# A change to a kernel

A Trainium2 kernel in Tile. Each change is traced through the code before it is run; then its result is given, and at the end why.

## The inputs

The reference program's inputs, by name, type and shape:

~~~text
L0_attn_x: float32 [8, 1024, 256]
L0_attn_w_qkv: float32 [768, 256]
L0_attn_w_proj: float32 [256, 256]
L0_attn_b_proj: float32 [256]
L0_ffn_gate_w: float32 [16, 256]
L0_ffn_gate_b: float32 [16]
L0_ffn_We1: float32 [16, 256, 128]
L0_ffn_be1: float32 [16, 128]
L0_ffn_We2: float32 [16, 128, 256]
L0_ffn_be2: float32 [16, 256]
L0_ffn_We3: float32 [16, 256, 128]
L0_ffn_be3: float32 [16, 128]
L0_ffn_ws1: float32 [256, 256]
L0_ffn_bs1: float32 [256]
L0_ffn_ws2: float32 [256, 256]
L0_ffn_bs2: float32 [256]
L0_ffn_ws3: float32 [256, 256]
L0_ffn_bs3: float32 [256]
~~~

## The kernel

This version passes the check below. Parts that the changes do not touch are left out, as marked.

~~~python
from contextlib import ExitStack
from functools import partial
import concourse.bass as bass
import concourse.tile as tile
from concourse import mybir
from concourse.ap import dram_disjoint_views
from concourse.masks import make_identity
from concourse._compat import with_exitstack
F32 = mybir.dt.float32
I32 = mybir.dt.int32
BF16 = mybir.dt.bfloat16
U32 = mybir.dt.uint32
AF = mybir.ActivationFunctionType
ALU = mybir.AluOpType
AX = mybir.AxisListType
PSUM = bass.MemoryType.PSUM
P = 128
BIG = 3.0e38
LN_EPS = 1e-5
ATTN_EPS = 1.1920928955078125e-07
@with_exitstack
def macaron_kernel(
# ... lines 23 to 39 left out
):
    nc = tc.nc
    B, N, D = x.shape
    E = wexp.shape[1]
    WROW = wexp.shape[2]
    HD = 16
    H = D // HD
    NT = N // P
    NC = D // P
    NS = ws1.shape[1] // P
    TB = 512
    TPB = TB // P
    NB = N // TB
    NG = 4
    EPG = E // NG
    T = B * N
    K = 2
    RB = 256
    NR = RB // P
    CAP = T + P
    DR = D + 8
    SKIP = 1 << 24
    HT = TPB
    VL = 8
    N1 = ((T - N) * K - E * (RB - 1)) // RB // VL * VL
    N2 = -(-((K * T - E) // P + E - NR * N1) // VL) * VL
    NBLK = N1 + N2 // NR
    NBH = -(-max(N1, N2 + 1) // VL) * VL
    MB = T // P
    USUAL = (K * T) // RB + E // NR // 2 + 1
    GC = P // HT
    const = ctx.enter_context(tc.tile_pool(name="const", bufs=1))
    wp = ctx.enter_context(tc.tile_pool(name="weights", bufs=1))
    xpool = ctx.enter_context(tc.tile_pool(name="xres", bufs=4))
    big = ctx.enter_context(tc.tile_pool(name="big", bufs=3))
    mid = ctx.enter_context(tc.tile_pool(name="mid", bufs=3))
    rp = ctx.enter_context(tc.tile_pool(name="route", bufs=1))
    ps_h = ctx.enter_context(tc.tile_pool(name="ps_h", bufs=2, space=PSUM))
    ps_y = ctx.enter_context(tc.tile_pool(name="ps_y", bufs=2, space=PSUM))
    ps_m = ctx.enter_context(tc.tile_pool(name="ps_m", bufs=2, space=PSUM))
# ... lines 80 to 85 left out
    ys_v = ys_d.rearrange("(k b p j) d -> k b p j d", k=K, b=B, p=P)
    xk_d = [tc.dram_tile([P, NT, D], F32, name=f"xk_{b}") for b in range(B)]
    xt_d = [tc.dram_tile([NB, P, NC, TB], F32, name=f"xt_{b}") for b in range(B)]
    def load_x(b, src, pieces=1):
        xt = xpool.tile([P, NT, D], F32, tag="x", name=f"x_{b}")
        n = NT // pieces
        for i in range(pieces):
            nc.sync.dma_start(
                out=xt[:, i * n : (i + 1) * n, :], in_=src[:, i * n : (i + 1) * n, :]
            )
        return xt
    xs = {0: load_x(0, x_v[0], 4)}
    ws1_sb = wp.tile([P, NC, NS * P], F32, name="ws1_sb")
    ws3_sb = wp.tile([P, NC, NS * P], F32, name="ws3_sb")
    ws2_sb = wp.tile([P, NS, D], F32, name="ws2_sb")
    nc.sync.dma_start(out=ws1_sb[:], in_=ws1.rearrange("(c p) i -> p c i", p=P))
    nc.sync.dma_start(out=ws3_sb[:], in_=ws3.rearrange("(c p) i -> p c i", p=P))
    gwT = wp.tile([P, NC, GC], F32, name="gwT")
    nc.vector.memset(gwT[:], 0.0)
    nc.sync.dma_start(out=gwT[:, :, 0:E], in_=gate_wT.rearrange("(c p) e -> p c e", p=P))
    bc = const.tile([P, 2 * NS], F32, name="bc")
    nc.sync.dma_start(out=bc[:], in_=bcol)
    nc.sync.dma_start(out=ws2_sb[:], in_=ws2.rearrange("(s p) d -> p s d", p=P))
    xs[1] = load_x(1, x_v[1], 2)
    gb = const.tile([P, E], F32, name="gb")
    nc.sync.dma_start(out=gb[:], in_=gate_b.partition_broadcast(P))
    hb2 = const.tile([P, D], F32, name="hb2")
    nc.sync.dma_start(out=hb2[:], in_=bs2.partition_broadcast(P))
    nc.vector.tensor_scalar(hb2[:], hb2[:], 0.5, None, ALU.mult)
    bpj = const.tile([P, D], F32, name="bpj")
    nc.sync.dma_start(out=bpj[:], in_=b_proj.partition_broadcast(P))
    wall = wp.tile([P, E, WROW], F32, name="wall")
    wqk_sb = wp.tile([P, NC, 2 * D], F32, name="wqk_sb")
    wv_sb = wp.tile([P, NC, D], F32, name="wv_sb")
    wproj_sb = wp.tile([P, NC, D], F32, name="wproj_sb")
    def load_late_weights():
        for g in range(4):
            es = slice(g * E // 4, (g + 1) * E // 4)
            nc.sync.dma_start(out=wall[:, es, :], in_=wexp[:, es, :])
        nc.sync.dma_start(out=wqk_sb[:], in_=w_qkT.rearrange("(c p) f -> p c f", p=P))
        nc.sync.dma_start(out=wv_sb[:], in_=w_v.rearrange("(c p) f -> p c f", p=P))
        nc.sync.dma_start(out=wproj_sb[:], in_=w_projT.rearrange("(c p) f -> p c f", p=P))
    ident = const.tile([P, P], F32, name="ident")
    make_identity(nc, ident[:])
    eps_ln = const.tile([P, 1], F32, name="eps_ln")
    nc.gpsimd.memset(eps_ln[:], LN_EPS)
    early = rp.tile([P, 1], F32, tag="rstd", name="early", bufs=2)
    nc.scalar.activation(early[:], eps_ln[:], AF.Sqrt)
    def ramp(n, first, step, name):
        t = const.tile([P, n], F32, name=name)
        nc.gpsimd.iota(
            t[:], pattern=[[step, n]], base=first, channel_multiplier=0,
            allow_small_or_imprecise_dtypes=True,
        )
        return t
# ... lines 141 to 144 left out
    before = const.tile([P, NG, NG], F32, name="before")
# ... lines 146 to 150 left out
    headmask = const.tile([P, P // HD, HD], F32, name="headmask")
# ... lines 152 to 160 left out
    mask2d = headmask.rearrange("p h d -> p (h d)")
    ones = const.tile([P, P], F32, name="ones")
    nc.gpsimd.memset(ones[:], 1.0)
    ones_c = const.tile([P, P], BF16, name="ones_c")
    nc.gpsimd.memset(ones_c[:], 1.0)
    nlow = const.tile([P, P], BF16, name="nlow")
# ... lines 167 to 169 left out
        base=0, channel_multiplier=1,
    )
    scanm = const.tile([P, E, NT], F32, name="scanm")
    nc.gpsimd.memset(scanm[:], 1.0)
    nc.gpsimd.memset(scanm[:, :, 0:1], 0.0)
    def half(tag, shape, name, dtype=F32):
        bufs = {"xn": 8, "xnT": 6, "k": 2}[tag]
        return big.tile(shape, dtype, tag=tag, name=name, bufs=bufs)
    def layernorm(xt, name, res, width, parts=1):
        n = NT // parts
        for part in range(parts):
            mv = rp.tile([P, n, 2], F32, tag="mv", name=f"mv_{name}_{part}", bufs=2)
            for t in range(n):
                st = rp.tile([P, 6], F32, tag="st", name=f"st_{name}_{part}_{t}", bufs=4)
                nc.vector.bn_stats(out=st[:], in_=xt[:, part * n + t, :])
                nc.vector.bn_aggr(out=mv[:, t, :], in_=st[:])
                if t % 2:
                    yield
            rstd = rp.tile([P, n], F32, tag="rstd", name=f"rstd_{name}_{part}", bufs=2)
            nc.scalar.activation(rstd[:], mv[:, :, 1], AF.Sqrt, bias=eps_ln[:])
            nc.vector.reciprocal(rstd[:], rstd[:])
            nmr = rp.tile([P, n], F32, tag="nmr", name=f"nmr_{name}_{part}", bufs=2)
            nc.vector.scalar_tensor_tensor(
                nmr[:], mv[:, :, 0], -1.0, rstd[:], ALU.mult, ALU.mult
            )
            for i in range(n):
                h, t = divmod(part * n + i, HT)
                if t == 0:
                    res.append(half("xn", [P, HT, width], f"xn_{name}_{h}"))
                nc.scalar.activation(
                    res[h][:, t, 0:D], xt[:, part * n + i, :], AF.Identity,
                    bias=nmr[:, i : i + 1], scale=rstd[:, i : i + 1],
                )
                if t == HT - 1:
                    yield
    def transposed(xns, name, res):
        for nb, xn in enumerate(xns):
            xnT = half("xnT", [P, NC, TB], f"xnT_{name}_{nb}")
            for c in range(NC):
                pt = ps_m.tile([P, TPB, P], F32, tag="m", name=f"pt_{name}_{nb}_{c}")
                for t in range(TPB):
                    nc.tensor.transpose(
                        pt[:, t, :], xn[:, t, c * P : (c + 1) * P], ident[:]
                    )
                nc.scalar.copy(xnT[:, c, :], pt.rearrange("p t n -> p (t n)"))
            res.append(xnT)
            yield
    def tile_of(halves, c, j):
        return halves[j // HT][:, c, (j % HT) * P : (j % HT + 1) * P]
    def pick_first_max(vals, n, name, oh):
        mx = rp.tile([P, NT], F32, tag="mx", name=f"mx_{name}")
# ... lines 221 to 231 left out
    def new_base(which):
        base = rp.tile([P, E], F32, tag="base", name=f"base_{which}", bufs=2)
        nc.gpsimd.tensor_copy(base[:], eoff[:])
        return base
    def route(base, which, b, xns, xnT, fine=False):
        name = f"{which}_{b}"
        pgT = ps_m.tile([P, NB, P], F32, tag="m", name=f"pgT_{name}")
        for nb in range(NB):
# ... lines 240 to 246 left out
        gT = mid.tile([P, NB, P], F32, tag="hb", name=f"gT_{name}", bufs=2)
        nc.scalar.copy(gT[:], pgT[:])
        yield
        pgs = ps_m.tile([P, NT, GC], F32, tag="m", name=f"pg_{name}")
        for nb in range(NB):
# ... lines 252 to 256 left out
        sm = rp.tile([P, NT], F32, tag="sm", name=f"sm_{name}")
        pr = rp.tile([P, NT, E], F32, tag="pr", name=f"pr_{name}")
# ... lines 259 to 263 left out
        nc.vector.tensor_reduce(sm[:], pr[:], axis=AX.X, op=ALU.add)
# ... lines 265 to 269 left out
        sc = rp.tile([P, NT, E], F32, tag="sc", name=f"sc_{name}")
# ... lines 271 to 273 left out
        pairs = sc.rearrange("p j (q two) -> p (j q) two", two=2)
        npair = NT * E // 2
        hi = rp.tile([P, npair], F32, tag="hi", name=f"hi_{name}")
        lo = rp.tile([P, npair], F32, tag="lo", name=f"lo_{name}")
# ... lines 278 to 281 left out
        gs = rp.tile([P, NT, NG], F32, tag="gs", name=f"gs_{name}")
        g2 = rp.tile([P, NT * NG], F32, tag="g2", name=f"g2_{name}")
        l2 = rp.tile([P, NT * NG], F32, tag="l2", name=f"l2_{name}")
# ... lines 285 to 291 left out
        cg = rp.tile([P, NT, NG, NG], F32, tag="cum", name=f"cg_{name}")
# ... lines 293 to 299 left out
        won = rp.tile([P, NT, NG], F32, tag="won", name=f"won_{name}")
        lost = rp.tile([P, NT, NG], F32, tag="lost", name=f"lost_{name}")
# ... lines 302 to 314 left out
        oh = rp.tile([P, NT, K, E], F32, tag="oh", name=f"oh_{name}")
        rest = rp.tile([P, NT, E], F32, tag="sel", name=f"rest_{name}")
# ... lines 317 to 320 left out
        sel = rp.tile([P, E, NT], BF16, tag="sel", name=f"sel_{name}")
        cum = rp.tile([P, E, NT], BF16, tag="cum", name=f"cum_{name}")
# ... lines 323 to 331 left out
        pr_ = ps_m.tile([P, E * NT + E], F32, tag="m", name=f"prk_{name}")
# ... lines 333 to 344 left out
        tmp2 = rp.tile([P, NT, K, E], F32, tag="tmp", name=f"tmpw_{name}")
# ... lines 346 to 348 left out
        cw = rp.tile([P, NT, K], F32, tag="cw", name=f"cw_{name}", bufs=2)
        nc.vector.tensor_reduce(cw[:], tmp2[:], axis=AX.X, op=ALU.add)
        rk = rp.tile([P, E, NT], F32, tag="sc", name=f"rk_{name}")
# ... lines 352 to 356 left out
        tmp = rp.tile([P, NT, K, E], F32, tag="tmp", name=f"tmp_{name}")
# ... lines 358 to 362 left out
        row = rp.tile([P, NT, K], F32, tag="row", name=f"row_{name}")
        nc.vector.tensor_reduce(row[:], tmp[:], axis=AX.X, op=ALU.add)
        rowi = rp.tile([P, NT, K], I32, tag="rowi", name=f"rowi_{name}", bufs=2)
# ... lines 366 to 393 left out
    def counts(base, name, unit):
        cnt = rp.tile([1, E], F32, tag="cnt", name=f"cnt_{name}", bufs=2)
        nc.vector.tensor_tensor(cnt[:], base[0:1, :], eoff[0:1, :], ALU.subtract)
        nc.vector.tensor_scalar(cnt[:], cnt[:], 1.0 / unit, None, ALU.mult)
        return cnt
    def whole(cnt, name, op):
        more = half("xn", [1, E, MB], f"more_{name}")
        nc.vector.tensor_tensor(
            more[:], cnt[:].unsqueeze(2).to_broadcast([1, E, MB]),
            iblk[0:1, 0:MB].unsqueeze(1).to_broadcast([1, E, MB]), op,
        )
        nblk = rp.tile([1, E], F32, tag="nb", name=f"nb_{name}")
        nc.vector.tensor_reduce(nblk[:], more[:], axis=AX.X, op=ALU.add)
        return nblk
    def listed(nblk, off, name, res, unit):
        end = rp.tile([1, E], F32, tag="end", name=f"end_{name}")
        nc.vector.tensor_tensor_scan(end[:], ones[0:1, 0:E], nblk[:], 0.0, ALU.mult, ALU.add)
        after = half("xn", [1, NBH, E], f"after_{name}", BF16)
# ... lines 412 to 420 left out
        if off is not None:
            step = rp.tile([1, E], F32, tag="step", name=f"step_{name}")
# ... lines 423 to 441 left out
        rmap = rp.tile([1, NBH], I32, tag="rmap", name=f"rmap_{name}", bufs=2)
        nc.vector.tensor_copy(rmap[:], rv)
        nc.vector.tensor_scalar(ev, ev, float(E - 1), None, ALU.min)
        emap = rp.tile([1, NBH], I32, tag="emap", name=f"emap_{name}", bufs=2)
# ... lines 446 to 448 left out
    def first_map(base, which):
        name = f"{which}a"
        cnt = counts(base, name, RB)
        nc.vector.tensor_scalar(cnt[:], cnt[:], -1.0, None, ALU.add)
        nblk = whole(cnt, name, ALU.is_ge)
        maps = []
        for _ in listed(nblk, None, name, maps, RB):
            pass
        end = rp.tile([1, E], F32, tag="done", name=f"done_{name}", bufs=2)
        nc.vector.tensor_tensor_scan(end[:], ones[0:1, 0:E], nblk[:], 0.0, ALU.mult, ALU.add)
        nc.vector.tensor_tensor(end[:], end[:], nblk[:], ALU.subtract)
        nc.vector.tensor_scalar(end[:], end[:], -1.0, float(N1), ALU.mult, ALU.add)
        nc.vector.tensor_scalar(end[:], end[:], 0.0, None, ALU.max)
        nc.vector.tensor_tensor(end[:], end[:], nblk[:], ALU.min)
        nc.vector.tensor_scalar(end[:], end[:], float(NR), None, ALU.mult)
        fill = half("xn", [P, DR], f"fill_{which}")
        nc.gpsimd.memset(fill[:], 0.0)
        nc.gpsimd.memset(fill[:, D : D + 1], float(SKIP))
        return maps, end, fill
    def second_map(base, which, maps, done):
        name = f"{which}b"
        last = rp.tile([1, E], I32, tag="last", name=f"last_{which}")
        nc.vector.tensor_copy(last[:], base[0:1, :])
        nblk = whole(counts(base, name, P), name, ALU.is_gt)
        nc.vector.tensor_tensor(nblk[:], nblk[:], done[:], ALU.subtract)
        yield last
        yield from listed(nblk, done, name, maps, P)
# ... lines 476 to 490 left out
        for _ in range(7):
# ... lines 492 to 494 left out
        last = next(other)
        yield
        fills = fill_up(last, fill)
        live = True
# ... lines 499 to 504 left out
    def blocks(maps, which, steps, between):
        ENG = mybir.EngineType
        W2 = 2 * NC * P + 2
        evals, rvals = {}, {}
        xg, b2c, wc, at, xgT, hh = {}, {}, {}, {}, {}, {}
# ... lines 510 to 527 left out
        def begins(i):
            return i % VL == 0 if i < N1 else (i - N1) % (VL // NR) == 0
        def rows(i):
            xg[i] = mid.tile([P, NR, DR], F32, tag="u1", name=f"xg_{which}_{i}", bufs=4)
# ... lines 532 to 542 left out
        def bias(i):
            if i < N1:
                b2c[i] = mid.tile([P, 1, D], F32, tag="b2c", name=f"b2c_{which}_{i}", bufs=4)
            else:
                b2c[i] = half("xn", [P, NR, D], f"b2c_{which}_{i}")
            for s, e in enumerate(evals[i]):
                nc.sync.dma_start(
                    out=b2c[i][:, s, :], in_=be2[bass.ds(e, 1), :].to_broadcast([P, D])
                )
        def weights(i):
            if i < N1:
                wc[i] = big.tile([P, 1, W2], F32, tag="wc", name=f"wc_{which}_{i}", bufs=3)
            else:
                wc[i] = half("xn", [P, NR, W2], f"wc_{which}_{i}")
            for s, e in enumerate(evals[i]):
                copy = nc.scalar.copy if s else nc.vector.tensor_copy
                copy(wc[i][:, s : s + 1, :], wall[:, bass.ds(e, 1), 0:W2])
        def transpose(i):
            pt = ps_m.tile([P, NC, RB], F32, tag="m", name=f"pxg_{which}_{i}")
            for s in range(NR):
                for c in range(NC):
                    nc.tensor.transpose(
                        pt[:, c, s * P : (s + 1) * P], xg[i][:, s, c * P : (c + 1) * P],
                        ident[:],
                    )
            xgT[i] = mid.tile([P, NC, RB], F32, tag="u2", name=f"xgT_{which}_{i}", bufs=3)
            nc.scalar.copy(xgT[i][:], pt[:])
            at[i] = mid.tile([P, NR, 2], F32, tag="at", name=f"at_{which}_{i}", bufs=6)
            nc.vector.tensor_copy(at[i][:, :, 0:1].bitcast(I32), xg[i][:, :, D : D + 1])
            nc.vector.tensor_copy(at[i][:, :, 1:2], xg[i][:, :, D + 1 : D + 2])
            xg.pop(i)
        def first(i):
            p1 = ps_h.tile([P, RB], F32, tag="p1", name=f"q1_{which}_{i}")
            p3 = ps_h.tile([P, RB], F32, tag="p3", name=f"q3_{which}_{i}")
# ... lines 577 to 586 left out
            h = mid.tile([P, RB], F32, tag="hb", name=f"hb_{which}_{i}", bufs=2)
# ... lines 588 to 593 left out
        def second(i):
            py = ps_y.tile([P, NR, D], F32, tag="y", name=f"qy_{which}_{i}")
            yo = mid.tile([P, NR, D], F32, tag="u3", name=f"yo_{which}_{i}", bufs=4)
# ... lines 597 to 619 left out
        AHEAD = 4
        BIAS = 2
# ... lines 622 to 663 left out
    def shared_units(xt, xnT, name):
        for nb in range(NB):
            nc.vector.tensor_tensor(
                xt[:, nb * HT : (nb + 1) * HT, :], xt[:, nb * HT : (nb + 1) * HT, :],
                hb2[:].unsqueeze(1).to_broadcast([P, HT, D]), ALU.add,
            )
            hs = []
            for s in range(NS):
                p1 = ps_h.tile([P, TB], F32, tag="p1", name=f"p1_{name}_{nb}_{s}")
                p3 = ps_h.tile([P, TB], F32, tag="p3", name=f"p3_{name}_{nb}_{s}")
                for pt, w in ((p1, ws1_sb), (p3, ws3_sb)):
                    for c in range(NC):
                        nc.tensor.matmul(
                            pt[:], w[:, c, s * P : (s + 1) * P], xnT[nb][:, c, :],
                            start=(c == 0), stop=(c == NC - 1),
                        )
                h = mid.tile([P, TB], F32, tag="u2", name=f"hs_{name}_{nb}_{s}", bufs=3)
                nc.scalar.activation(h[:], p1[:], AF.Silu, bias=bc[:, s : s + 1])
                nc.vector.scalar_tensor_tensor(
                    h[:], p3[:], bc[:, NS + s : NS + s + 1], h[:], ALU.add, ALU.mult
                )
                hs.append(h)
                yield
            for t0 in range(0, TPB, 2):
                py = ps_y.tile([P, 2, D], F32, tag="y", name=f"py_{name}_{nb}_{t0}")
                for t in (t0, t0 + 1):
                    for s in range(NS):
                        nc.tensor.matmul(
                            py[:, t - t0, :], hs[s][:, t * P : (t + 1) * P], ws2_sb[:, s, :],
                            start=(s == 0), stop=(s == NS - 1),
                        )
                j = nb * TPB + t0
                nc.vector.scalar_tensor_tensor(
                    xt[:, j : j + 2, :], py[:], 0.5, xt[:, j : j + 2, :], ALU.mult, ALU.add
                )
                yield
    def combine(which, b, xt):
        for j in range(0, NT, 2):
            for k in range(K):
                y = mid.tile([P, 2, D], F32, tag="u1", name=f"y_{which}_{b}_{j}_{k}", bufs=4)
                nc.sync.dma_start(out=y[:], in_=ys_v[k, b, :, j : j + 2, :])
                nc.vector.tensor_tensor(
                    xt[:, j : j + 2, :], xt[:, j : j + 2, :], y[:], ALU.add
                )
            yield
    def attention(b, xt, axn, axnT):
        kh, qh = [], []
        ks = mid.tile([P, NB, D], F32, tag="u3", name=f"ks_{b}", bufs=4)
        pgs = [
            ps_h.tile([P, D], F32, tag="p3", name=f"pgs_{b}_{c}") for c in range(NC)
        ]
        nc.vector.tensor_tensor(
            xt[:], xt[:], bpj[:].unsqueeze(1).to_broadcast([P, NT, D]), ALU.add
        )
        for j in range(NT):
            nb, t = divmod(j, HT)
            if t == 0:
                kh.append(half("k", [P, HT, D], f"k_{b}_{nb}"))
                qh.append(half("xn", [P, HT, D], f"q_{b}_{nb}"))
            pk = ps_h.tile([P, 2, D], F32, tag="p1", name=f"pk_{b}_{j}")
            for c in range(NC):
                nc.tensor.matmul(
                    pk.rearrange("p k d -> p (k d)"), tile_of(axnT, c, j), wqk_sb[:, c, :],
                    start=(c == 0), stop=(c == NC - 1),
                )
            nc.scalar.activation(kh[nb][:, t, :], pk[:, 1, :], AF.Relu)
            nc.scalar.activation(qh[nb][:, t, :], pk[:, 0, :], AF.Relu)
            for c in range(NC):
                nc.tensor.matmul(
                    pgs[c][:], axn[nb][:, t, c * P : (c + 1) * P], kh[nb][:, t, :],
                    start=(j == 0), stop=(j == NT - 1),
                )
            if t == HT - 1:
                nc.vector.tensor_reduce(
                    ks[:, nb, :], kh[nb].rearrange("p j d -> p d j"), axis=AX.X, op=ALU.add
                )
            yield
        pks = ps_y.tile([P, D], F32, tag="y", name=f"pks_{b}")
        for nb in range(NB):
            nc.tensor.matmul(
                pks[:], ones[:], ks[:, nb, :], start=(nb == 0), stop=(nb == NB - 1)
            )
        ksb = mid.tile([P, D], F32, tag="b2c", name=f"ksb_{b}", bufs=4)
        nc.scalar.copy(ksb[:], pks[:])
        gs = big.tile([P, NC, D], F32, tag="wc", name=f"gsum_{b}", bufs=3)
        for c in range(NC):
            nc.scalar.copy(gs[:, c, :], pgs[c][:])
        yield
        qT = []
        for nb in range(NB):
            den = rp.tile([P, HT, H], F32, tag="den", name=f"den_{b}_{nb}", bufs=1)
            qk = half("k", [P, HT, D], f"qk_{b}_{nb}")
            nc.vector.tensor_tensor(
                qk[:], qh[nb][:], ksb[:].unsqueeze(1).to_broadcast([P, HT, D]), ALU.mult
            )
            nc.vector.tensor_reduce(
                den[:], qk.rearrange("p j (h d) -> p j h d", d=HD), axis=AX.X, op=ALU.add
            )
            nc.vector.tensor_scalar(den[:], den[:], ATTN_EPS, None, ALU.add)
            nc.vector.reciprocal(den[:], den[:])
            qv = qh[nb].rearrange("p j (h d) -> p j h d", d=HD)
            nc.vector.tensor_tensor(
                qv, qv, den[:].unsqueeze(3).to_broadcast([P, HT, H, HD]), ALU.mult
            )
            yield
        cm = mid.tile([P, NC, P], F32, tag="hb", name=f"cm_{b}", bufs=2)
        for c2 in range(NC):
            pcx = ps_h.tile([P, P], F32, tag="p3", name=f"pcx_{b}_{c2}")
            for c in range(NC):
                nc.tensor.matmul(
                    pcx[:], wv_sb[:, c, c2 * P : (c2 + 1) * P],
                    gs[:, c, c2 * P : (c2 + 1) * P], start=(c == 0), stop=(c == NC - 1),
                )
            nc.vector.tensor_tensor(cm[:, c2, :], pcx[:], mask2d, ALU.mult)
        mm = big.tile([P, NC, D], F32, tag="wc", name=f"mm_{b}", bufs=3)
        for c2 in range(NC):
            pm = ps_y.tile([P, D], F32, tag="y", name=f"pm_{b}_{c2}")
            nc.tensor.matmul(pm[:], cm[:, c2, :], wproj_sb[:, c2, :], start=True, stop=True)
            nc.scalar.copy(mm[:, c2, :], pm[:])
        yield
        yield from transposed(qh, f"q{b}", qT)
        for j in range(0, NT, 2):
            pp = ps_y.tile([P, 2, D], F32, tag="y", name=f"pp_{b}_{j}")
            for t in range(2):
                for c in range(NC):
                    nc.tensor.matmul(
                        pp[:, t, :], tile_of(qT, c, j + t), mm[:, c, :],
                        start=(c == 0), stop=(c == NC - 1),
                    )
            nc.vector.tensor_tensor(xt[:, j : j + 2, :], pp[:], xt[:, j : j + 2, :], ALU.add)
            yield
    def part(gen, n):
        for _ in range(n):
            next(gen, None)
            yield
    def run(*gens):
        live = [g for g in gens if g is not None]
        while live:
            for g in list(live):
                if next(g, StopIteration) is StopIteration:
                    live.remove(g)
    xns, xnTs = {}, {}
    def normed(which, b):
        xns[b], xnTs[b] = [], []
        parts = NT // 2 if (which, b) == (0, 0) else 1
        yield from layernorm(xs[b], f"f{which}_{b}", xns[b], DR, parts)
        yield from transposed(xns[b], f"f{which}_{b}", xnTs[b])
    LATE = 3
    base = new_base(0)
    for r in range(B + 1):
# ... lines 814 to 818 left out
        routing = None
# ... lines 820 to 826 left out
        run(
            normed(0, r) if r < B else None,
            routing if r < B else part(routing, 2),
# ... lines 830 to 834 left out
    def park(b, j):
        nc.sync.dma_start(out=xk_d[b][:, j : j + 1, :], in_=xs[b][:, j : j + 1, :])
    def fetch(b, j):
        if j == 0:
            xs[b] = xpool.tile([P, NT, D], F32, tag="x", name=f"xf_{b}")
        nc.sync.dma_start(out=xs[b][:, j : j + 1, :], in_=xk_d[b][:, j : j + 1, :])
    def by_block(acts):
        res = {}
        for i, a in enumerate(acts):
            res.setdefault(N1 + i * (USUAL - N1) // len(acts), []).append(a)
        return res
# ... lines 846 to 853 left out
    late = shared_units(xs[s], xnTs.pop(s), f"s0_{s}")
    base = new_base(1)
    axns, last = {}, []
    def begin(b):
        yield from combine(0, b, xs[b])
        axns[b] = ([], [])
        yield from layernorm(xs[b], f"a{b}", axns[b][0], D)
        yield from transposed(axns[b][0], f"a{b}", axns[b][1])
    def finish(b):
        yield from normed(1, b)
        if b < B - LATE:
            nc.sync.dma_start(out=xk_d[b][:], in_=xs.pop(b)[:])
            for nb in range(NB):
                nc.sync.dma_start(out=xt_d[b][nb], in_=xnTs[b][nb][:])
        if b == B - 1:
            last.extend(first_map(base, 1))
        routing = route(base, 1, b, xns.pop(b), xnTs[b], b == B - 1)
        if b == B - 1:
            last.append(routing)
            routing = part(routing, 2)
        yield from routing
    for r in range(B + 2):
        if 2 <= r + 1 < B - 1:
            xs[r + 1] = load_x(r + 1, xk_d[r + 1])
        s = r - 3
        run(
            finish(r - 2) if r >= 2 else None,
            attention(r - 1, xs[r - 1], *axns.pop(r - 1)) if 1 <= r <= B else None,
            begin(r) if r < B else None,
            late if r == 0 else None,
            shared_units(xs[s], xnTs.pop(s), f"s1_{s}") if s >= B - LATE else None,
        )
        if r == 0:
            nc.sync.dma_start(out=xk_d[B - 1][:], in_=xs.pop(B - 1)[:])
        if r == B - 2:
            xs[B - 1] = load_x(B - 1, xk_d[B - 1])
    s = B - 1
    run(shared_units(xs[s], xnTs.pop(s), f"s1_{s}"))
    tc.no_sync_barrier()
    def reload(b):
        xs[b] = load_x(b, xk_d[b])
        xnTs[b] = []
        for nb in range(NB):
            xnT = half("xnT", [P, NC, TB], f"xnTr_{b}_{nb}")
            nc.sync.dma_start(out=xnT[:], in_=xt_d[b][nb])
            xnTs[b].append(xnT)
    def reload_part(b, nb, c):
        if (nb, c) == (0, 0):
            xnTs[b] = []
        if c == 0:
            xnTs[b].append(half("xnT", [P, NC, TB], f"xnTr_{b}_{nb}"))
        nc.sync.dma_start(out=xnTs[b][nb][:, c, :], in_=xt_d[b][nb][:, c, :])
    moves = [partial(fetch, 0, j) for j in range(NT)]
    moves += [partial(reload_part, 0, nb, c) for nb in range(NB) for c in range(NC)]
    maps, done, fill, routing = last
    blocks(maps, 1, behind(routing, base, 1, maps, done, fill), by_block(moves))
    late = list(range(B - LATE, B))
    for b in range(B - LATE):
        if b + 1 < B - LATE:
            reload(b + 1)
        run(
            shared_units(xs[b], xnTs.pop(b), f"s1_{b}"),
            combine(1, late[0], xs[late[0]]) if late else None,
            combine(1, b, xs[b]),
# ... lines 918 to 920 left out
_SHAPE = (8, 1024, 256)
def kernel(**inputs):
# ... lines 923 to 927 left out
    E, NS = f("be1").shape[0], f("bs1").shape[0] // P
    D = f("We1").shape[1]
# ... lines 930 to 936 left out
        axis=2,
# ... lines 938 to 958 left out
    for name, v in given.items():
        v = _np.ascontiguousarray(v)
        arrays[f"in_{name}_dram"] = v
        args.append(
            nc.dram_tensor(
# ... lines 964 to 966 left out
    args.append(nc.dram_tensor("out_0_dram", _SHAPE, F32, kind="ExternalOutput").ap())
# ... lines 968 to 972 left out
~~~

## The check

Each version is built for the chip and then run in the instruction-level simulator with its race detector on. The run must end, and the outputs must be finite and agree with the reference within bounds. A version can fail by a data race, a semaphore race, a deadlock, NaN or inf, wrong values, a read of memory that it has not written, or a refusal by the build. The simulator fills memory that was never written with NaN and refuses most reads of bytes that still belong to an earlier tile. Tile gives a tile its slot at its first write; tiles of one tag take their slots in the order in which the code first writes them, while other ready work may be reordered; a deadlock over slots is found when the kernel is built. The race detector takes semaphore waits and drains, with what follows from them, as order. Queue order serves between TensorE's matmuls and transposes, except in the row-tile case below; on another engine it does not order a compute instruction's write after an earlier compute instruction's read, whatever the distance. It also counts as data races, when nothing orders them, two engines on one PSUM bank and 32-partition quadrant, reads included; two matmuls from different row tiles of one tiling mode into one bank and quadrant; and two Pool instructions in which different Q7 cores both read or both write the same 16 partitions, the cores being counted from each operand's start partition. A wait on an engine's compute instruction covers its earlier compute instructions. Most reads of SBUF or PSUM bytes last written under another tensor's name are refused, padding included.

## Change 1, to the kernel above

~~~diff
--- before.py
+++ after.py
@@ -112,8 +112,7 @@
     hb2 = const.tile([P, D], F32, name="hb2")
     nc.sync.dma_start(out=hb2[:], in_=bs2.partition_broadcast(P))
     nc.vector.tensor_scalar(hb2[:], hb2[:], 0.5, None, ALU.mult)
-    bpj = const.tile([P, D], F32, name="bpj")
-    nc.sync.dma_start(out=bpj[:], in_=b_proj.partition_broadcast(P))
+    bpj_d = tc.dram_tile([NT, D], F32, name="bpj_d")
     wall = wp.tile([P, E, WROW], F32, name="wall")
     wqk_sb = wp.tile([P, NC, 2 * D], F32, name="wqk_sb")
     wv_sb = wp.tile([P, NC, D], F32, name="wv_sb")
@@ -125,6 +124,7 @@
         nc.sync.dma_start(out=wqk_sb[:], in_=w_qkT.rearrange("(c p) f -> p c f", p=P))
         nc.sync.dma_start(out=wv_sb[:], in_=w_v.rearrange("(c p) f -> p c f", p=P))
         nc.sync.dma_start(out=wproj_sb[:], in_=w_projT.rearrange("(c p) f -> p c f", p=P))
+        nc.sync.dma_start(out=bpj_d[:, :], in_=b_proj.partition_broadcast(NT))
     ident = const.tile([P, P], F32, name="ident")
     make_identity(nc, ident[:])
     eps_ln = const.tile([P, 1], F32, name="eps_ln")
@@ -175,44 +175,58 @@
     def half(tag, shape, name, dtype=F32):
         bufs = {"xn": 8, "xnT": 6, "k": 2}[tag]
         return big.tile(shape, dtype, tag=tag, name=name, bufs=bufs)
+    class Norm:
+        def __init__(self, xt, first, n, name, rows, width):
+            self.xt, self.first, self.n, self.name = xt, first, n, name
+            self.rows_, self.width = rows, width
+            self.mv = rp.tile([P, n, 2], F32, tag="mv", name=f"mv_{name}", bufs=2)
+        def stats(self, t):
+            st = rp.tile([P, 6], F32, tag="st", name=f"st_{self.name}_{t}", bufs=4)
+            nc.vector.bn_stats(out=st[:], in_=self.xt[:, self.first + t, :])
+            nc.vector.bn_aggr(out=self.mv[:, t, :], in_=st[:])
+        def scale(self):
+            mv = self.mv
+            self.rstd = rp.tile([P, self.n], F32, tag="rstd", name=f"rstd_{self.name}", bufs=2)
+            nc.scalar.activation(self.rstd[:], mv[:, :, 1], AF.Sqrt, bias=eps_ln[:])
+            nc.vector.reciprocal(self.rstd[:], self.rstd[:])
+            self.nmr = rp.tile([P, self.n], F32, tag="nmr", name=f"nmr_{self.name}", bufs=2)
+            nc.vector.scalar_tensor_tensor(
+                self.nmr[:], mv[:, :, 0], -1.0, self.rstd[:], ALU.mult, ALU.mult
+            )
+        def row(self, i):
+            h, t = divmod(self.first + i, HT)
+            if t == 0:
+                self.rows_.append(half("xn", [P, HT, self.width], f"xn_{self.name}_{h}"))
+            nc.scalar.activation(
+                self.rows_[h][:, t, 0:D], self.xt[:, self.first + i, :], AF.Identity,
+                bias=self.nmr[:, i : i + 1], scale=self.rstd[:, i : i + 1],
+            )
     def layernorm(xt, name, res, width, parts=1):
         n = NT // parts
         for part in range(parts):
-            mv = rp.tile([P, n, 2], F32, tag="mv", name=f"mv_{name}_{part}", bufs=2)
+            norm = Norm(xt, part * n, n, f"{name}_{part}", res, width)
             for t in range(n):
-                st = rp.tile([P, 6], F32, tag="st", name=f"st_{name}_{part}_{t}", bufs=4)
-                nc.vector.bn_stats(out=st[:], in_=xt[:, part * n + t, :])
-                nc.vector.bn_aggr(out=mv[:, t, :], in_=st[:])
+                norm.stats(t)
                 if t % 2:
                     yield
-            rstd = rp.tile([P, n], F32, tag="rstd", name=f"rstd_{name}_{part}", bufs=2)
-            nc.scalar.activation(rstd[:], mv[:, :, 1], AF.Sqrt, bias=eps_ln[:])
-            nc.vector.reciprocal(rstd[:], rstd[:])
-            nmr = rp.tile([P, n], F32, tag="nmr", name=f"nmr_{name}_{part}", bufs=2)
-            nc.vector.scalar_tensor_tensor(
-                nmr[:], mv[:, :, 0], -1.0, rstd[:], ALU.mult, ALU.mult
-            )
+            norm.scale()
             for i in range(n):
-                h, t = divmod(part * n + i, HT)
-                if t == 0:
-                    res.append(half("xn", [P, HT, width], f"xn_{name}_{h}"))
-                nc.scalar.activation(
-                    res[h][:, t, 0:D], xt[:, part * n + i, :], AF.Identity,
-                    bias=nmr[:, i : i + 1], scale=rstd[:, i : i + 1],
-                )
-                if t == HT - 1:
+                norm.row(i)
+                if (part * n + i) % HT == HT - 1:
                     yield
+    def turn(tiles, name, res):
+        xnT = half("xnT", [P, NC, TB], f"xnT_{name}")
+        for c in range(NC):
+            pt = ps_m.tile([P, TPB, P], F32, tag="m", name=f"pt_{name}_{c}")
+            for t in range(TPB):
+                nc.tensor.transpose(pt[:, t, :], tiles[t][:, c * P : (c + 1) * P], ident[:])
+            nc.scalar.copy(xnT[:, c, :], pt.rearrange("p t n -> p (t n)"))
+        res.append(xnT)
+    def turn_half(xns, nb, name, res):
+        turn([xns[nb][:, t, :] for t in range(HT)], f"{name}_{nb}", res)
     def transposed(xns, name, res):
-        for nb, xn in enumerate(xns):
-            xnT = half("xnT", [P, NC, TB], f"xnT_{name}_{nb}")
-            for c in range(NC):
-                pt = ps_m.tile([P, TPB, P], F32, tag="m", name=f"pt_{name}_{nb}_{c}")
-                for t in range(TPB):
-                    nc.tensor.transpose(
-                        pt[:, t, :], xn[:, t, c * P : (c + 1) * P], ident[:]
-                    )
-                nc.scalar.copy(xnT[:, c, :], pt.rearrange("p t n -> p (t n)"))
-            res.append(xnT)
+        for nb in range(NB):
+            turn_half(xns, nb, name, res)
             yield
     def tile_of(halves, c, j):
         return halves[j // HT][:, c, (j % HT) * P : (j % HT + 1) * P]
@@ -261,6 +275,8 @@
             pr[:], pg, sm[:].unsqueeze(2).to_broadcast([P, NT, E]), ALU.subtract
         )
         nc.scalar.activation(pr[:], pr[:], AF.Exp)
+        if fine:
+            yield
         nc.vector.tensor_reduce(sm[:], pr[:], axis=AX.X, op=ALU.add)
         nc.vector.reciprocal(sm[:], sm[:])
         nc.vector.tensor_tensor(
@@ -697,101 +713,130 @@
                     xt[:, j : j + 2, :], py[:], 0.5, xt[:, j : j + 2, :], ALU.mult, ALU.add
                 )
                 yield
-    def combine(which, b, xt):
+    def combine(b, xt):
         for j in range(0, NT, 2):
             for k in range(K):
-                y = mid.tile([P, 2, D], F32, tag="u1", name=f"y_{which}_{b}_{j}_{k}", bufs=4)
+                y = mid.tile([P, 2, D], F32, tag="u1", name=f"y_{b}_{j}_{k}", bufs=4)
                 nc.sync.dma_start(out=y[:], in_=ys_v[k, b, :, j : j + 2, :])
                 nc.vector.tensor_tensor(
                     xt[:, j : j + 2, :], xt[:, j : j + 2, :], y[:], ALU.add
                 )
             yield
-    def attention(b, xt, axn, axnT):
-        kh, qh = [], []
-        ks = mid.tile([P, NB, D], F32, tag="u3", name=f"ks_{b}", bufs=4)
-        pgs = [
-            ps_h.tile([P, D], F32, tag="p3", name=f"pgs_{b}_{c}") for c in range(NC)
-        ]
-        nc.vector.tensor_tensor(
-            xt[:], xt[:], bpj[:].unsqueeze(1).to_broadcast([P, NT, D]), ALU.add
-        )
-        for j in range(NT):
-            nb, t = divmod(j, HT)
+    def add_outputs(b, xt, parts=1):
+        n = NT // parts
+        for k in range(K):
+            for i in range(parts):
+                js = slice(i * n, (i + 1) * n)
+                nc.gpsimd.dma_start(
+                    out=xt[:, js, :], in_=ys_v[k, b, :, js, :], accum_op=ALU.add
+                )
+    def add_rows(xt, src):
+        nc.gpsimd.dma_start(
+            out=xt.rearrange("p j d -> p (j d)"),
+            in_=src.rearrange("j d -> (j d)").partition_broadcast(P), accum_op=ALU.add,
+        )
+    class Attention:
+        def __init__(self, b, xt, axn, axnT):
+            self.b, self.xt, self.axn, self.axnT = b, xt, axn, axnT
+            self.kh, self.qh, self.ks, self.qT = [], [], [], []
+        def products(self, j):
+            b, (nb, t) = self.b, divmod(j, HT)
             if t == 0:
-                kh.append(half("k", [P, HT, D], f"k_{b}_{nb}"))
-                qh.append(half("xn", [P, HT, D], f"q_{b}_{nb}"))
+                self.kh.append(half("k", [P, HT, D], f"k_{b}_{nb}"))
+            if t % 2 == 0:
+                tag = ("u1", "u3")[nb]
+                self.qh.append(mid.tile([P, 2, D], F32, tag=tag, name=f"q_{b}_{j}", bufs=4))
             pk = ps_h.tile([P, 2, D], F32, tag="p1", name=f"pk_{b}_{j}")
             for c in range(NC):
                 nc.tensor.matmul(
-                    pk.rearrange("p k d -> p (k d)"), tile_of(axnT, c, j), wqk_sb[:, c, :],
+                    pk.rearrange("p k d -> p (k d)"), tile_of(self.axnT, c, j), wqk_sb[:, c, :],
                     start=(c == 0), stop=(c == NC - 1),
                 )
-            nc.scalar.activation(kh[nb][:, t, :], pk[:, 1, :], AF.Relu)
-            nc.scalar.activation(qh[nb][:, t, :], pk[:, 0, :], AF.Relu)
+            nc.scalar.activation(self.kh[nb][:, t, :], pk[:, 1, :], AF.Relu)
+            nc.scalar.activation(self.qh[j // 2][:, j % 2, :], pk[:, 0, :], AF.Relu)
+        def over_tokens(self, j):
+            nb, t = divmod(j, HT)
+            if j == 0:
+                self.pgs = [
+                    ps_h.tile([P, D], F32, tag="p3", name=f"pgs_{self.b}_{c}") for c in range(NC)
+                ]
             for c in range(NC):
                 nc.tensor.matmul(
-                    pgs[c][:], axn[nb][:, t, c * P : (c + 1) * P], kh[nb][:, t, :],
-                    start=(j == 0), stop=(j == NT - 1),
-                )
-            if t == HT - 1:
+                    self.pgs[c][:], self.axn[nb][:, t, c * P : (c + 1) * P],
+                    self.kh[nb][:, t, :], start=(j == 0), stop=(j == NT - 1),
+                )
+        def sum_k(self, nb):
+            ks = mid.tile([P, D], F32, tag="b2c", name=f"ks_{self.b}_{nb}", bufs=4)
+            nc.vector.tensor_reduce(
+                ks[:], self.kh[nb].rearrange("p j d -> p d j"), axis=AX.X, op=ALU.add
+            )
+            self.ks.append(ks)
+        def sums(self):
+            self.gs = big.tile([P, NC, D], F32, tag="wc", name=f"gsum_{self.b}", bufs=3)
+            for c in range(NC):
+                nc.scalar.copy(self.gs[:, c, :], self.pgs[c][:])
+            pks = ps_y.tile([P, D], F32, tag="y", name=f"pks_{self.b}")
+            for nb in range(NB):
+                nc.tensor.matmul(
+                    pks[:], ones[:], self.ks[nb][:], start=(nb == 0), stop=(nb == NB - 1)
+                )
+            self.ksb = mid.tile([P, D], F32, tag="b2c", name=f"ksb_{self.b}", bufs=4)
+            nc.scalar.copy(self.ksb[:], pks[:])
+        def context(self):
+            self.cm = mid.tile([P, NC, P], F32, tag="hb", name=f"cm_{self.b}", bufs=2)
+            for c2 in range(NC):
+                pcx = ps_y.tile([P, P], F32, tag="y", name=f"pcx_{self.b}_{c2}")
+                for c in range(NC):
+                    nc.tensor.matmul(
+                        pcx[:], wv_sb[:, c, c2 * P : (c2 + 1) * P],
+                        self.gs[:, c, c2 * P : (c2 + 1) * P],
+                        start=(c == 0), stop=(c == NC - 1),
+                    )
+                nc.vector.tensor_tensor(self.cm[:, c2, :], pcx[:], mask2d, ALU.mult)
+        def project(self):
+            self.mm = big.tile([P, NC, D], F32, tag="wc", name=f"mm_{self.b}", bufs=3)
+            for c2 in range(NC):
+                pm = ps_y.tile([P, D], F32, tag="y", name=f"pm_{self.b}_{c2}")
+                nc.tensor.matmul(
+                    pm[:], self.cm[:, c2, :], wproj_sb[:, c2, :], start=True, stop=True
+                )
+                nc.scalar.copy(self.mm[:, c2, :], pm[:])
+        def scale_q(self, nb):
+            b = self.b
+            den = rp.tile([P, 2, 2, H], F32, tag="den", name=f"den_{b}_{nb}", bufs=1)
+            pairs = self.qh[2 * nb : 2 * nb + 2]
+            for i, q in enumerate(pairs):
+                qk = mid.tile([P, 2, D], F32, tag="u2", name=f"qk_{b}_{nb}_{i}", bufs=3)
+                nc.vector.tensor_tensor(
+                    qk[:], q[:], self.ksb[:].unsqueeze(1).to_broadcast([P, 2, D]), ALU.mult
+                )
                 nc.vector.tensor_reduce(
-                    ks[:, nb, :], kh[nb].rearrange("p j d -> p d j"), axis=AX.X, op=ALU.add
-                )
-            yield
-        pks = ps_y.tile([P, D], F32, tag="y", name=f"pks_{b}")
-        for nb in range(NB):
-            nc.tensor.matmul(
-                pks[:], ones[:], ks[:, nb, :], start=(nb == 0), stop=(nb == NB - 1)
-            )
-        ksb = mid.tile([P, D], F32, tag="b2c", name=f"ksb_{b}", bufs=4)
-        nc.scalar.copy(ksb[:], pks[:])
-        gs = big.tile([P, NC, D], F32, tag="wc", name=f"gsum_{b}", bufs=3)
-        for c in range(NC):
-            nc.scalar.copy(gs[:, c, :], pgs[c][:])
-        yield
-        qT = []
-        for nb in range(NB):
-            den = rp.tile([P, HT, H], F32, tag="den", name=f"den_{b}_{nb}", bufs=1)
-            qk = half("k", [P, HT, D], f"qk_{b}_{nb}")
-            nc.vector.tensor_tensor(
-                qk[:], qh[nb][:], ksb[:].unsqueeze(1).to_broadcast([P, HT, D]), ALU.mult
-            )
-            nc.vector.tensor_reduce(
-                den[:], qk.rearrange("p j (h d) -> p j h d", d=HD), axis=AX.X, op=ALU.add
-            )
+                    den[:, i, :, :], qk.rearrange("p j (h d) -> p j h d", d=HD),
+                    axis=AX.X, op=ALU.add,
+                )
             nc.vector.tensor_scalar(den[:], den[:], ATTN_EPS, None, ALU.add)
             nc.vector.reciprocal(den[:], den[:])
-            qv = qh[nb].rearrange("p j (h d) -> p j h d", d=HD)
-            nc.vector.tensor_tensor(
-                qv, qv, den[:].unsqueeze(3).to_broadcast([P, HT, H, HD]), ALU.mult
-            )
-            yield
-        cm = mid.tile([P, NC, P], F32, tag="hb", name=f"cm_{b}", bufs=2)
-        for c2 in range(NC):
-            pcx = ps_h.tile([P, P], F32, tag="p3", name=f"pcx_{b}_{c2}")
-            for c in range(NC):
-                nc.tensor.matmul(
-                    pcx[:], wv_sb[:, c, c2 * P : (c2 + 1) * P],
-                    gs[:, c, c2 * P : (c2 + 1) * P], start=(c == 0), stop=(c == NC - 1),
-                )
-            nc.vector.tensor_tensor(cm[:, c2, :], pcx[:], mask2d, ALU.mult)
-        mm = big.tile([P, NC, D], F32, tag="wc", name=f"mm_{b}", bufs=3)
-        for c2 in range(NC):
-            pm = ps_y.tile([P, D], F32, tag="y", name=f"pm_{b}_{c2}")
-            nc.tensor.matmul(pm[:], cm[:, c2, :], wproj_sb[:, c2, :], start=True, stop=True)
-            nc.scalar.copy(mm[:, c2, :], pm[:])
-        yield
-        yield from transposed(qh, f"q{b}", qT)
-        for j in range(0, NT, 2):
-            pp = ps_y.tile([P, 2, D], F32, tag="y", name=f"pp_{b}_{j}")
+            for i, q in enumerate(pairs):
+                qv = q.rearrange("p j (h d) -> p j h d", d=HD)
+                nc.vector.tensor_tensor(
+                    qv, qv, den[:, i, :, :].unsqueeze(3).to_broadcast([P, 2, H, HD]), ALU.mult
+                )
+        def turn_q(self, nb):
+            pairs = self.qh[2 * nb : 2 * nb + 2]
+            turn(
+                [q[:, t, :] for q in pairs for t in range(2)], f"q{self.b}_{nb}", self.qT
+            )
+        def add(self, j):
+            pp = ps_y.tile([P, 2, D], F32, tag="y", name=f"pp_{self.b}_{j}")
             for t in range(2):
                 for c in range(NC):
                     nc.tensor.matmul(
-                        pp[:, t, :], tile_of(qT, c, j + t), mm[:, c, :],
+                        pp[:, t, :], tile_of(self.qT, c, j + t), self.mm[:, c, :],
                         start=(c == 0), stop=(c == NC - 1),
                     )
-            nc.vector.tensor_tensor(xt[:, j : j + 2, :], pp[:], xt[:, j : j + 2, :], ALU.add)
-            yield
+            nc.vector.tensor_tensor(
+                self.xt[:, j : j + 2, :], pp[:], self.xt[:, j : j + 2, :], ALU.add
+            )
     def part(gen, n):
         for _ in range(n):
             next(gen, None)
@@ -826,7 +871,7 @@
             run(routing)
         run(
             normed(0, r) if r < B else None,
-            routing if r < B else part(routing, 2),
+            routing if r < B else part(routing, 3),
             shared_units(xs[s], xnTs.pop(s), f"s0_{s}") if s >= 0 else None,
         )
         if 0 <= s < B - LATE:
@@ -853,43 +898,156 @@
     s = B - 1
     late = shared_units(xs[s], xnTs.pop(s), f"s0_{s}")
     base = new_base(1)
-    axns, last = {}, []
-    def begin(b):
-        yield from combine(0, b, xs[b])
-        axns[b] = ([], [])
-        yield from layernorm(xs[b], f"a{b}", axns[b][0], D)
-        yield from transposed(axns[b][0], f"a{b}", axns[b][1])
-    def finish(b):
-        yield from normed(1, b)
-        if b < B - LATE:
-            nc.sync.dma_start(out=xk_d[b][:], in_=xs.pop(b)[:])
-            for nb in range(NB):
-                nc.sync.dma_start(out=xt_d[b][nb], in_=xnTs[b][nb][:])
-        if b == B - 1:
-            last.extend(first_map(base, 1))
-        routing = route(base, 1, b, xns.pop(b), xnTs[b], b == B - 1)
-        if b == B - 1:
-            last.append(routing)
-            routing = part(routing, 2)
-        yield from routing
-    for r in range(B + 2):
-        if 2 <= r + 1 < B - 1:
-            xs[r + 1] = load_x(r + 1, xk_d[r + 1])
-        s = r - 3
-        run(
-            finish(r - 2) if r >= 2 else None,
-            attention(r - 1, xs[r - 1], *axns.pop(r - 1)) if 1 <= r <= B else None,
-            begin(r) if r < B else None,
-            late if r == 0 else None,
-            shared_units(xs[s], xnTs.pop(s), f"s1_{s}") if s >= B - LATE else None,
-        )
-        if r == 0:
-            nc.sync.dma_start(out=xk_d[B - 1][:], in_=xs.pop(B - 1)[:])
-        if r == B - 2:
-            xs[B - 1] = load_x(B - 1, xk_d[B - 1])
-    s = B - 1
-    run(shared_units(xs[s], xnTs.pop(s), f"s1_{s}"))
-    tc.no_sync_barrier()
+    norm_a, norm_f, att, routes = {}, {}, {}, {}
+    axn, axnT = {}, {}
+    late_ffn = {B + 1: B - 3, B + 2: B - 2}
+    first = []
+    def steps_of(gen, n):
+        for _ in range(n):
+            next(gen, None)
+    def slot(r, s):
+        g, a, p, f = r, r - 1, r - 2, r - 3
+        G, A, Q, F = (0 <= b < B for b in (g, a, p, f))
+        if A:
+            att[a].products(s)
+            if s > 0:
+                att[a].over_tokens(s - 1)
+        old = routes.get(f - 1)
+        if s == 0:
+            if Q:
+                att[p].over_tokens(NT - 1)
+                att[p].sum_k(1)
+                att[p].sums()
+            if A:
+                turn_half(axn[a], 1, f"a{a}", axnT[a])
+                add_rows(xs[a], bpj_d)
+            if F:
+                norm_f[f].stats(6)
+                norm_f[f].stats(7)
+                norm_f[f].scale()
+                norm_f[f].row(0)
+                norm_f[f].row(1)
+                if f < B - LATE:
+                    nc.sync.dma_start(out=xk_d[f][:], in_=xs[f][:])
+            if f == B - 1:
+                first.extend(first_map(base, 1))
+        elif s == 1:
+            if Q:
+                att[p].context()
+            if F:
+                for i in (2, 3, 4):
+                    norm_f[f].row(i)
+            if Q:
+                att[p].scale_q(0)
+            if F:
+                turn_half(xns[f], 0, f"f1_{f}", xnTs[f])
+        elif s == 2:
+            if Q:
+                att[p].project()
+            if F:
+                for i in (5, 6, 7):
+                    norm_f[f].row(i)
+            if Q:
+                att[p].scale_q(1)
+                att[p].turn_q(0)
+            if F:
+                turn_half(xns[f], 1, f"f1_{f}", xnTs[f])
+        elif s == 3:
+            if F:
+                if f < B - LATE:
+                    xs.pop(f)
+                routes[f] = route(base, 1, f, xns.pop(f), xnTs[f], True)
+                next(routes[f])
+            if Q:
+                att[p].turn_q(1)
+            if 2 <= r + 1 < B:
+                xs[r + 1] = load_x(r + 1, xk_d[r + 1])
+            if G:
+                norm_a[g] = Norm(xs[g], 0, NT, f"a{g}", axn.setdefault(g, []), D)
+                for t in range(4):
+                    norm_a[g].stats(t)
+            if Q:
+                att[p].add(0)
+        elif s == 4:
+            if F:
+                next(routes[f])
+                if f < B - LATE:
+                    for nb in range(NB):
+                        nc.sync.dma_start(out=xt_d[f][nb], in_=xnTs[f][nb][:])
+                    xnTs.pop(f)
+            if A:
+                att[a].sum_k(0)
+            if G:
+                norm_a[g].stats(4)
+                norm_a[g].stats(5)
+            if Q:
+                att[p].add(2)
+            if F:
+                next(routes[f])
+        if s < 4 and old is not None and f - 1 < B - 1:
+            steps_of(old, 4)
+        if s == 4 and 2 <= r + 1 < B:
+            add_outputs(r + 1, xs[r + 1])
+        if s == 5:
+            if Q:
+                att[p].add(4)
+            if F and f < B - 1:
+                next(routes[f])
+            if G:
+                norm_a[g].stats(6)
+                norm_a[g].stats(7)
+                norm_a[g].scale()
+            if Q:
+                xns[p], xnTs[p] = [], []
+                norm_f[p] = Norm(xs[p], 0, NT, f"f1_{p}", xns[p], DR)
+                norm_f[p].stats(0)
+                norm_f[p].stats(1)
+        elif s == 6:
+            if Q:
+                att[p].add(6)
+            if F and f < B - 1:
+                steps_of(routes[f], 2)
+            if G:
+                for i in range(4):
+                    norm_a[g].row(i)
+            if Q:
+                norm_f[p].stats(2)
+                norm_f[p].stats(3)
+        elif s == 7:
+            if F and f < B - 1:
+                steps_of(routes[f], 2)
+            if G:
+                for i in range(4, 8):
+                    norm_a[g].row(i)
+                axnT[g] = []
+                turn_half(axn[g], 0, f"a{g}", axnT[g])
+            if Q:
+                norm_f[p].stats(4)
+                norm_f[p].stats(5)
+            if F and f < B - 1:
+                next(routes[f])
+    with tc.manual_schedule():
+        add_outputs(0, xs[0], 2)
+        add_outputs(1, xs[1])
+        for r in range(B + 3):
+            if 1 <= r <= B:
+                axnT_, xt_ = axnT[r - 1], xs[r - 1]
+                att[r - 1] = Attention(r - 1, xt_, axn[r - 1], axnT_)
+            filler = late if r == 0 else None
+            if r in late_ffn:
+                s = late_ffn[r]
+                filler = shared_units(xs[s], xnTs.pop(s), f"s1_{s}")
+            for i in range(8):
+                slot(r, i)
+                if filler is not None:
+                    next(filler, None)
+            if filler is not None:
+                run(filler)
+            if r == 0:
+                nc.sync.dma_start(out=xk_d[B - 1][:], in_=xs.pop(B - 1)[:])
+        s = B - 1
+        run(shared_units(xs[s], xnTs.pop(s), f"s1_{s}"))
+    last = first + [routes[B - 1]]
     def reload(b):
         xs[b] = load_x(b, xk_d[b])
         xnTs[b] = []
@@ -913,8 +1071,8 @@
             reload(b + 1)
         run(
             shared_units(xs[b], xnTs.pop(b), f"s1_{b}"),
-            combine(1, late[0], xs[late[0]]) if late else None,
-            combine(1, b, xs[b]),
+            combine(late[0], xs[late[0]]) if late else None,
+            combine(b, xs[b]),
         )
         for o in (late.pop(0), b) if late else (b,):
             nc.sync.dma_start(out=out_v[o], in_=xs.pop(o)[:])
~~~

### Trace

**1. Hunks, in order.**
- `bpj` (SBUF) gives way to the DRAM tile `bpj_d` [8, 256].
- `load_late_weights` gains the DMA that fills `bpj_d`.
- `layernorm` becomes class `Norm`; `transposed` becomes `turn` and `turn_half`. Tags: mv, st, rstd, nmr, xn, xnT, PSUM m.
- `route` gains a yield after Exp under `fine`.
- `combine` loses `which`; `add_outputs` and `add_rows` are accumulating GpSimd DMAs into tag x.
- `attention` becomes a class: q moves to u1/u3, qk to u2, ks to b2c, pcx to PSUM y.
- `part(routing, 2)` becomes 3.
- The second phase becomes `slot(r, s)` under `tc.manual_schedule()`; `tc.no_sync_barrier()` goes.

B=8, N=1024, D=256, so NT=8, NB=2, NC=2, HT=4.

**2. `bpj_d`.** Is it written, and with the right shape? `out=bpj_d[:, :], in_=b_proj.partition_broadcast(NT)` writes 8 rows of 256. `add_rows` reads `(j d)` as 2048 elements broadcast to 128 partitions, into `xt` viewed [128, 2048]. Element j*256+d receives b_proj[d], as the removed broadcast add gave. The destination names each element once. The call to `load_late_weights` is in a left-out line; it also loads `wall`, which the first phase needs.

**3. Accumulating DMAs.** The Trainium skill's DMA page allows accumulation only from GpSimd, and warns that another access to the same bytes must wait for the earlier accumulate's semaphore. Both helpers use `nc.gpsimd.dma_start` with float32 on both sides. For k=0 and k=1 the destinations are identical slices of one tile, so the second is a tracked write after write, and Tile emits the wait. `ys_v[k, b, :, js, :]` has shape [128, n, 256], equal to `xt[:, js, :]`. `add_outputs(0, xs[0], 2)` covers 0:4 and 4:8. Each batch is added once: 0 and 1 before the loop, 2 to 7 at s=4 of round r=b-1.

**4. Values of x by time.** Batch 2: loaded at r=1 s=3, outputs added at s=4, stats from r=2 s=3, rows at s=6 and 7. Its bias add is at r=3 s=0, after those rows. `att.add` 0, 2, 4, 6 run at r=4 s=3, 4, 5, 6. The second norm's stats 0,1 follow at s=5, 2,3 at s=6, 4,5 at s=7 and 6,7 at r=5 s=0. Each comes after the add that completes its rows. The park to `xk_d[2]` at r=5 s=0 therefore holds the finished value.

**5. Slots of x (4).** Do loads ever wait on something later in the fixed order? At r=3 s=3, batches 0 to 3 are live. Batch 0's last readers are its park DMA (s=0) and rows 5 to 7 (s=2), before the load of 4. At r=0, batches 0, 1 and 7 are live; 7 is parked when the round ends and its slot is taken at r=1 or later. At r=6, batch 7 is loaded as 3 leaves. At the end 5, 6 and 7 remain. The order closes.

**6. xn (8) and xnT (6).** At s=0 of a middle round: `axn[p]` 2 until `over_tokens(7)`, `axn[a]` 2, `xns[f-1]` 2 while scatters last, then `xns[f]` up to 2. That is 8, and `axn[p]` is done before `row(0)` of f. The next `axn[g]` comes at s=6, after the old route's steps end at s=3. xnT: `axnT[a]` 2, `xnTs[f]` 2, qT 2, making 6 at s=3; qT ends at `add(6)`, s=6, before the half at s=7. At r=9: `xnTs[5]` 2 for the filler, `xnTs[6]` 2, qT of 7 2, again 6. At r=10: `xnTs[6]` and `xnTs[7]`, 4.

**7. k (2).** `products(0)` of a comes before `sum_k(1)` of p at s=0, which looks like a cycle. The new kh[0] takes the slot of p's kh[0], whose last readers are `over_tokens(3)` and `sum_k(0)`, both at s=4 of the round before. p's kh[1] ends at s=0; a's kh[1] is first written at s=4. No cycle.

**8. Other tags.** u1 holds two q of p and two of a, 4 slots; p's are read last by `turn_q(0)` at s=2, and a's second is written at s=2. u3 is alike, with `turn_q(1)` at s=3. u2 (3) at r=9: one filler hs at s=1, at most two at s=2, so a slot is left for each qk, which dies at its reduce. b2c: ks, ks, ksb, three at s=0. wc: gs and mm. hb: cm, gT. mv: a's at s=3 to 5, f's from s=5 to the next s=0, two slots.

**9. PSUM.** Pool total is 2+2+2+2 = 8 banks. `pgs` take both p3 slots from s=1 of a round to s=0 of the next. Could a filler need p3 meanwhile? Fillers run at r=0 (no attention), 9 and 10. At r=9, `sums()` copies both `pgs` in slot 0 before the first `next(filler, None)`. Each accumulation group owns a bank. `pcx` in y is read before a third y tile needs its slot.

**10. Operands.** `den` is [P, 2, 2, H], 64 floats as before; `den[:, i]` is [P, 2, H] for both reduce and multiply. `turn` receives [P, width] views. No GpSimd operand is in PSUM. u1 tiles of [2, 256] fit its [2, 264]. SBUF does not grow.

**11. Route steps.** A route receives nexts 1, 2, 1, 2, 3 at s=3 to 7, nine in all, then 16 in the next round: 25. Is that enough to finish, and does `first_map(base, 1)` at r=10 s=0 see batch 6 in `base`? That call precedes the next `steps_of(old, 4)`, so `base` must be updated within nine steps. For the last batch, `behind` resumes after 3 steps and takes 7 in `for _ in range(7)` before `second_map` reads `base`; ten bounds the update from above without fixing it. The `base` update and most yields are in left-out lines. This stays open. For batch 7, three nexts match `part(routing, 3)`: the old two plus the new yield.

**12. Removed barrier.** Later reads of `xk_d` and `xt_d` are of tiles whose writers are printed, so Tile has the dependencies. Scheduling across the end of the manual block is builder behaviour that the printed lines do not show.

**13. Weighing.** Printed slots, banks, shapes and value times agree. The leading doubt is step 11: an update of `base` in a tenth step would leave batch 6 out of the first block map. A deadlock from manual order ranks next, though every printed tag closed. The riskiest new access is the pair of accumulating DMAs on one x slice, closed by the tracked write after write on `xt[:, js, :]`. The forecast is a pass.

Verdict before the run: it passes the check (chance of passing: 68 in 100).

### Result

The version passed the check. It also gave the right result on a Trainium2 chip.

## Why change 1 passed

A near version deadlocked:

~~~text
DeadlockException: Deadlock detected!
Tile p3_s1_5_0_0_9210 (needed by I-9213, InstMatmult from kernel.py::692) is waiting for a slot of tag 'p3' of pool 'ps_h' (bufs=2); all of that tag's slots are held by pgs_7_0_8884, pgs_7_1_8885.
If the tiles on a line above must be live at the same time, raise bufs= for their tag or give some of them another tag.
  line 1126, in kernel: with tile.TileContext(nc) as tc:
~~~

From that version to this one:

~~~diff
--- before.py
+++ after.py
@@ -906,9 +906,7 @@
         for _ in range(n):
             next(gen, None)
-    def slot(r, s, filler):
+    def slot(r, s):
         g, a, p, f = r, r - 1, r - 2, r - 3
         G, A, Q, F = (0 <= b < B for b in (g, a, p, f))
-        if filler is not None:
-            next(filler, None)
         if A:
             att[a].products(s)
@@ -1041,5 +1039,7 @@
                 filler = shared_units(xs[s], xnTs.pop(s), f"s1_{s}")
             for i in range(8):
-                slot(r, i, filler)
+                slot(r, i)
+                if filler is not None:
+                    next(filler, None)
             if filler is not None:
                 run(filler)
~~~

The tightest place is PSUM tag `p3` at r=9 (B=8). There `late_ffn` gives `s=5`, so the filler is `shared_units` of batch 5, and p=7. `pgs_7_0` and `pgs_7_1` fill both slots of `p3`. They are last written by `over_tokens(NT - 1)` and last read by the copies in `sums()`, both in the `s == 0` branch of `slot`.

In this version `slot(r, i)` stands before `next(filler, None)`. The two `nc.scalar.copy(self.gs[:, c, :], self.pgs[c][:])` are therefore written before the filler's first `p3` matmul.

The near version called `next(filler, None)` at the top of `slot`. At r=9, i=0 that put the matmul on `p3_s1_5_0_0` ahead of the instructions that free the slots. The message names just this: that tile waits for tag `p3` (bufs=2), and `pgs_7_0_8884` and `pgs_7_1_8885` hold all of it.

The deciding rule, that all slots of the tag are held while a later tile needs one, is in the message. That the matmul could not be moved behind the copies is likely the effect of `tc.manual_schedule()`, whose definition is not printed. Fillers at r=0 and r=10 meet no live `pgs`: no attention has begun at r=0, and batch 7's sums are done by r=10.

The trace in hindsight. The forecast was right, and step 9 decided it. It asked whether a filler needs `p3` while `pgs` are live, and closed this with `sums()` running before the first `next(filler, None)` at r=9, which is the very order the near version broke. One sentence of step 9 is false: an accumulation group does not always own a bank, since `add` puts two groups (t=0 and t=1) into one `pp` tile of 2 × 256 floats, which is one 2 KiB bank, and `shared_units` does the same with `py`. This does no harm, because the first group is complete before the second starts in other columns. Recounted: 9 route steps, then 16, make 25; the tag x, xn and xnT counts stand.

Step 11 was left open on unseen lines. The pass settles that `first_map(base, 1)` gives correct maps, though not in which step `base` is updated. Step 12 rested on unseen builder behaviour across the end of the manual block, and the run and the chip result show no fault there. Step 6's scatters and reads of `xns` in `route` are also in left-out lines.

To carry over. When generator work is interleaved into a hand-ordered Tile schedule, check for every shared PSUM tag that the last read of the tiles holding all its slots is written before the filler's first write to that tag, in the round where the two meet.
